# A change to a kernel

A Trainium2 kernel in raw Bass. Each change is traced through the code before it is run; then its result is given, and at the end why.

## The inputs

From the reference program:

~~~python
kernel_name = 'mk_decoder_preln_d2_seqx_r8_d6f03a'
~~~

The reference program's inputs, by name, type and shape:

~~~text
x: float32 [32, 56, 128]
ctx_1024: float32 [32, 1500, 128]
L0_attn_Wq: float32 [128, 128]
L0_attn_Wk: float32 [128, 128]
L0_attn_Wv: float32 [128, 128]
L0_attn_rel_table: float32 [255, 16]
L0_attn_gamma: float32 [128]
L0_attn_beta: float32 [128]
L0_xattn_Wq: float32 [128, 1024]
L0_xattn_bq: float32 [1024]
L0_xattn_Wk: float32 [128, 1024]
L0_xattn_bk: float32 [1024]
L0_xattn_Wv: float32 [128, 1024]
L0_xattn_bv: float32 [1024]
L0_xattn_Wo: float32 [1024, 128]
L0_xattn_bo: float32 [128]
L0_ffn_Wg: float32 [128, 8]
L0_ffn_W1: float32 [8, 128, 512]
L0_ffn_b1: float32 [8, 512]
L0_ffn_W2: float32 [8, 512, 128]
L0_ffn_b2: float32 [8, 128]
L1_attn_k1: float32 [16, 128]
L1_attn_k2: float32 [16, 128]
L1_attn_k3: float32 [16, 128]
L1_attn_a1: float32 [16, 64, 1]
L1_attn_a2: float32 [16, 64, 1]
L1_attn_b1: float32 [16, 64, 1]
L1_attn_b2: float32 [16, 64, 1]
L1_attn_c: float32 [16, 64, 1]
L1_attn_value_weight: float32 [16, 128, 64]
L1_attn_output_weight: float32 [16, 128, 64]
L1_xattn_Wq: float32 [128, 128]
L1_xattn_Wk: float32 [128, 128]
L1_xattn_Wv: float32 [128, 128]
L1_xattn_Wo: float32 [128, 128]
L1_ffn_shared_gate: float32 [256, 128]
L1_ffn_shared_up: float32 [256, 128]
L1_ffn_shared_down: float32 [128, 256]
L1_ffn_gate_w: float32 [8, 128, 256]
L1_ffn_up_w: float32 [8, 128, 256]
L1_ffn_down_w: float32 [8, 256, 128]
L1_ffn_router_w: float32 [8, 128]
L1_ffn_routing_bias: float32 [8]
~~~

## The kernel

This version passes the check below. Parts that the changes do not touch are left out, as marked.

~~~python
import numpy as np
import concourse.bass as bass
from contextlib import ExitStack
from concourse import mybir
ALU = mybir.AluOpType
ACT = mybir.ActivationFunctionType
F32 = mybir.dt.float32
BF16 = mybir.dt.bfloat16
F16 = mybir.dt.float16
I32 = mybir.dt.int32
U32 = mybir.dt.uint32
AX = mybir.AxisListType.X
B, S, D, H = 32, 56, 128, 16
# ... lines 14 to 29 left out
    def wait_ge(self, sem, n):
        if self.had.get(id(sem), 0) < n:
            self.had[id(sem)] = n
            self.e.wait_ge(sem, n)
class Signal:
    def __init__(self, sem, base, step):
        self.sem, self.base, self.step = sem, base, step
# ... lines 37 to 42 left out
        if engine in self.parts:
            self.parts[engine](e, w)
def decoder(nc, a, out):
    with ExitStack() as ctx:
# ... lines 47 to 56 left out
        ps = ctx.enter_context(nc.psum_tensor("ps", [128, 8, 512], F32))
# ... lines 58 to 129 left out
        def final_pe(e, w, k, t, free, banks=(7, 7)):
# ... lines 131 to 139 left out
        free = [None] * 8
# ... lines 141 to 154 left out
        def l0_attn():
# ... lines 156 to 179 left out
            doubled, v_mm, v_cp = signal("doubled", 8), signal("v_mm", 8), signal("v_cp", 8)
# ... lines 181 to 207 left out
            def pe(e, w):
# ... lines 209 to 222 left out
                def project(n):
# ... lines 224 to 231 left out
                    for v in (2 * n, 2 * n + 1):
# ... lines 233 to 239 left out
                        m.then_inc(v_mm.sem, 1)
                        free[bk] = v_cp(v + 1)
# ... lines 242 to 258 left out
                for t in range(NT + 5):
                    if t + 1 < NT:
                        scores(t + 1)
                    if t == 1:
                        w.wait_ge(*v_cp(8))
# ... lines 264 to 300 left out
            def dve(e, w):
                for n in range(6):
# ... lines 303 to 313 left out
                    if n >= 2:
                        w.wait_ge(*par_in(1))
                        for v in (2 * n - 4, 2 * n - 3):
                            w.wait_ge(*v_mm(v + 1))
                            e.tensor_tensor(Vb[0:112, 4 * v:4 * v + 4, :, 0:16],
                                            ps[0:112, 4 + v % 4, :].rearrange("p (b c n) -> p b c n", b=4, c=8),
                                            pm[0:112].rearrange("p (c n) -> p c n", c=8).unsqueeze(1)
                                            .broadcast_to([112, 4, 8, 16]), ALU.mult).then_inc(v_cp.sem, 1)
# ... lines 322 to 403 left out
            def pool(e, w):
# ... lines 405 to 412 left out
                for n in range(5):
# ... lines 414 to 416 left out
                    if n:
                        for v in (2 * n - 2, 2 * n - 1):
                            w.wait_ge(*ln_out(0, 2 * v + 1))
                            if v >= 2:
                                w.wait_ge(*v_mm(v - 1))
# ... lines 422 to 450 left out
        def l0_xattn():
# ... lines 452 to 480 left out
            v_mm, v_cp = signal("v_mm", B), signal("v_cp", B)
# ... lines 482 to 516 left out
            def pe_values(e, w, t):
                wr = wv.rearrange("p (c r d) -> p r c d", c=8, r=2)
                for b in range(2):
# ... lines 520 to 523 left out
                    m.then_inc(v_mm.sem, 1)
                    free[V_BANK + b] = v_cp(2 * t + b + 1)
# ... lines 526 to 538 left out
            def pe(e, w):
# ... lines 540 to 567 left out
                def apply(t):
                    w.wait_ge(*v_cp(2 * t + 2))
# ... lines 570 to 661 left out
            def act_values(e, w, t):
                if t >= 2:
                    w.wait_ge(*applied(t - 1))
                for b in range(2):
                    w.wait_ge(*v_mm(2 * t + b + 1))
                    e.copy(V[0:120, t % 2, b, :], ps[0:120, V_BANK + b, :]).then_inc(v_cp.sem, 1)
# ... lines 668 to 698 left out
            def pool(e, w):
# ... lines 700 to 703 left out
                for t in range(NT + 1):
# ... lines 705 to 724 left out
                    if t + 1 < NT:
                        w.wait_ge(*v_mm(2 * t + 4))
# ... lines 727 to 1192 left out
                    if i in norm_at:
                        w.wait_ge(*routed(2))
                        ln_copy(e, w, 3, norm_at[i], 5)
                stages[3].parts["front_act"](e, w)
            def scatter(e, w, c, n):
                lo, hi = SPLIT[c]
                t, k = divmod(n, 2)
                w.wait_ge(*blank_in(4))
                w.wait_ge(*ln(NX, 2, lo + t))
                w.wait_ge(*sel(NSEL * c + 26))
                e.indirect_dma_start(XS[c], bass.IndirectOffsetOnAxis(IDX[:, lo + t, k:k + 1], 0), XN[:, lo + t, :], None) \
                    .then_inc(scattered[c].sem, 16)
            def gather(e, w, t):
                c, j = divmod(t, 8)
                w.wait_ge(*blank_in(4))
                w.wait_ge(*routed(2))
                for mark in chunk_out(c):
                    w.wait_ge(*mark)
                if c:
                    w.wait_ge(*combined(t - 8))
                for k in range(2):
                    e.indirect_dma_start(xT[:, 256 * j + 128 * k:256 * j + 128 * k + 128], None, YS[c],
                                         bass.IndirectOffsetOnAxis(IDX[:, t, k:k + 1], 0)).then_inc(gathered[j].sem, 16)
            def early_pool(e, w, t, place):
                n = 5 * (t - 12) + place
                if t >= 12 and n < 16:
                    scatter(e, w, 0, n)
            def pool(e, w):
                for n in range(16):
                    scatter(e, w, 1, n)
                for j in range(10):
                    if j >= 2:
                        ln_power(e, w, 3, j - 2)
                    if j < 8:
                        gather(e, w, j)
            return Stage(load=load, prep_pool=prep_pool, early_sp=early_sp, early_pe=early_pe, early_dve=early_dve, early_act=early_act,
                         early_pool=early_pool, sp=sp, pe=pe, dve=dve, act=act, pool=pool, gather=gather, combine=combine,
                         combined=combined, late=lambda: [g(4) for g in gathered], words=place["used"],
                         end=lambda: [y_cp(NI), down_mm(NI), gated(4 * NI), kept(11), w_cp(NI)] + chunk_out(1))
        def l1_attn():
            vw = mem(1024)
            ow = mem(1024).rearrange("p (c n) -> p c n", c=8)
            k3 = mem(48)
            tri = mem(128)
            P1, P2 = PP[:, 0:16], PP[:, 16:32]
            spare = mem(4 * 1024).rearrange("p (i n) -> p i n", i=4)
            z = mem(NT * 48).rearrange("p (t n) -> p t n", t=NT)
            U, O = spare[:, 0:2], spare[:, 2:4]
            Vs = mem(2 * 1024).rearrange("p (i n) -> p i n", i=2)
            O2 = mem(1024)
            den = mem(256).rearrange("p (t n) -> p t n", t=NT)
            OT = mem(2 * 1024).rearrange("p (i c n) -> p i c n", i=2, c=8)
            xT = XT[1]
            p = "L1_attn_"
            loads = [(vw, a[p + "value_weight"]), (ow, a[p + "output_weight"]), (k3, a[p + "k123"]),
                     (tri, a["c_tri"])]
            a1_in = signal("a1_in", len(loads), 16)
            z_mm, v_mm, z_step, z_exp, v_cp, u_mul = (signal(n, c) for n, c in (("z_mm", 2), ("v_mm", 16), ("z_step", 6),
                                                                             ("z_exp", 2), ("v_cp", 16), ("u_mul", 16)))
            runz_mm = signal("runz_mm", 2)
            run_mm, d_step, o_mul, o2_mul, o_add = (signal(n, c) for n, c in (("run_mm", 16), ("d_step", 12), ("o_mul", 16),
                                                                         ("o2_mul", 16), ("o_add", 16)))
            turned, o_cp, projected, joined = signal("turned", 32), signal("o_cp", 32), signal("projected", 16), signal("joined", 16)
            h16 = lambda v: v.rearrange("p (h k) -> p h k", h=16)
            wide = lambda v: v.unsqueeze(2).broadcast_to([128, 16, 64])
            def load(e, w):
                for dst, src in loads:
                    e.dma_start(dst, src).then_inc(a1_in.sem, 16)
            Z_BANK, X_BANK = 2, 7
            F_AT = ((3, 0), (2, 128))
            def factors(e, w, t):
                g, i = divmod(t, 8)
                bk, o = F_AT[g]
                w.wait_ge(*ln_out(3, t))
                if i == 0 and free[bk]:
                    w.wait_ge(*free[bk])
                m = e.matmul(ps[:, bk, o + 48 * i:o + 48 * i + 48], xT[:, 128 * t:128 * t + 128], k3, start=True, stop=True)
                if i == 7:
                    m.then_inc(z_mm.sem, 1)
                    free[bk] = z_step(3 * g + 2)
            def project(e, w, t):
                lhs = xT[:, 128 * t:128 * t + 128]
                w.wait_ge(*ln_out(3, t))
                for bk in range(2):
                    if free[bk]:
                        w.wait_ge(*free[bk])
                    m = e.matmul(ps[:, bk, :], lhs, vw[:, 512 * bk:512 * bk + 512], start=True, stop=True)
                m.then_inc(v_mm.sem, 1)
                free[0] = free[1] = v_cp(t + 1)
            def clip(e, w, g):
                bk, o = F_AT[g]
                zs = ps[:, bk, o:o + 384].rearrange("p (t k) -> p t k", t=8)
                zg = z[:, 8 * g:8 * g + 8]
                w.wait_ge(*tabled(1))
                w.wait_ge(*z_mm(g + 1))
                e.tensor_tensor(zg[:, :, 0:16], zs[:, :, 0:16], P1.unsqueeze(1).broadcast_to([128, 8, 16]), ALU.add) \
                    .then_inc(z_step.sem, 1)
                e.tensor_scalar(zg[:, :, 16:48], zs[:, :, 16:48], 20.0, -20.0, ALU.min, ALU.max).then_inc(z_step.sem, 1)
                w.wait_ge(*z_step(3 * g + 1))
                e.tensor_scalar(zg[:, :, 0:16], zg[:, :, 0:16], 20.0, -20.0, ALU.min, ALU.max).then_inc(z_step.sem, 1)
            def exponent(e, w, g):
                w.wait_ge(*z_step(3 * g + 3))
# ... lines 1295 to 1303 stand in the diff
                dg = den[:, 8 * g:8 * g + 8]
                diag, more = zg[:, :, 16:32], zg[:, :, 32:48]
                s = 6 * g
                w.wait_ge(*z_exp(g + 1))
                w.wait_ge(*p2_exp(1))
                e.tensor_tensor(more, more, P2.unsqueeze(1).broadcast_to([128, 8, 16]), ALU.mult).then_inc(d_step.sem, 1)
                w.wait_ge(*d_step(s + 1))
                w.wait_ge(*runz_mm(g + 1))
                e.tensor_tensor(dg, ps[:, Z_BANK, 0:128].rearrange("p (t n) -> p t n", t=8), more, ALU.mult) \
                    .then_inc(d_step.sem, 1)
                w.wait_ge(*d_step(s + 2))
                e.tensor_tensor(dg, dg, diag, ALU.add).then_inc(d_step.sem, 1)
                w.wait_ge(*d_step(s + 3))
                e.reciprocal(dg, dg).then_inc(d_step.sem, 1)
                w.wait_ge(*d_step(s + 4))
                e.tensor_tensor(diag, diag, dg, ALU.mult).then_inc(d_step.sem, 1)
                e.tensor_tensor(more, more, dg, ALU.mult).then_inc(d_step.sem, 1)
            def front_pe(e, w):
                w.wait_ge(*a1_in(len(loads)))
                for t in range(8):
                    factors(e, w, t)
                project(e, w, 0)
            def front_dve(e, w):
# ... lines 1327 to 1333 stand in the diff
                    w.wait_ge(*z_exp(g + 1))
                    e.matmul(ps[:, Z_BANK, 0:128], tri, z[:, 8 * g:8 * g + 8, 0:16], start=True, stop=True) \
                        .then_inc(runz_mm.sem, 1)
                    free[Z_BANK] = d_step(6 * g + 2)
                def running(t):
                    w.wait_ge(*u_mul(t + 1))
                    for hf in range(2):
                        w.wait_ge(*free[3 + hf])
                        m = e.matmul(ps[:, 3 + hf, :], tri, U[:, t % 2, 512 * hf:512 * hf + 512], start=True, stop=True)
                    m.then_inc(run_mm.sem, 1)
                    free[3] = free[4] = o_mul(t + 1)
                def turn(t):
                    w.wait_ge(*o_add(t + 1))
                    for hf in range(2):
                        if free[5 + hf]:
                            w.wait_ge(*free[5 + hf])
                        for c in range(4):
                            k = 4 * hf + c
                            m = e.transpose(ps[:, 5 + hf, 128 * c:128 * c + 128], O[:, t % 2, 128 * k:128 * k + 128], ident[:, :])
                        m.then_inc(turned.sem, 1)
                        free[5 + hf] = o_cp(2 * t + hf + 1)
                def output(t):
                    w.wait_ge(*free[X_BANK])
                    for c in range(8):
                        w.wait_ge(*o_cp(2 * t + c // 4 + 1))
                        m = e.matmul(ps[:, X_BANK, 0:128], OT[:, t % 2, c, :], ow[:, c, :], start=(c == 0), stop=(c == 7))
                    m.then_inc(projected.sem, 1)
                    free[X_BANK] = joined(t + 1)
                run_factors(0)
                for t in range(1, NT + 4):
                    if t < NT:
                        project(e, w, t)
                    if t <= NT:
                        running(t - 1)
                    if t == 7:
                        run_factors(1)
                    for u in LATE_NORM.get(t - 2, ()):
                        ln_turn(e, w, 3, u, Z_BANK, free)
                    stages[4].parts["early_pe"](e, w, t)
                    if t >= 4:
                        ln_turn(e, w, 4, t - 4, X_BANK, free)
                    if 2 <= t <= NT + 1:
                        turn(t - 2)
                    if 3 <= t <= NT + 2:
                        output(t - 3)
                    if t == 6:
                        for i in range(8, NT):
                            factors(e, w, i)
            LATE_GATHER = {0: (8, 9, 10), 1: (11, 12), 2: (13, 14), 3: (15,)}
            LATE_NORM = {1: (8, 9), 2: (10, 11), 3: (12, 13), 4: (14, 15)}
            def dve(e, w):
                for t in range(NT + 4):
                    if t >= 4:
                        ln_scale(e, w, 4, t - 4)
# ... lines 1388 to 1396 stand in the diff
                    if 0 <= u < NT:
                        if u >= 2:
                            w.wait_ge(*turned(2 * u - 2))
                        w.wait_ge(*run_mm(u + 1))
                        w.wait_ge(*d_step(6 * (u // 8) + 6))
                        e.tensor_tensor(h16(O[:, u % 2]), ps[:, 3:5, :].rearrange("p b (h k) -> p (b h) k", h=8),
                                        wide(z[:, u, 32:48]), ALU.mult).then_inc(o_mul.sem, 1)
                        w.wait_ge(*o_mul(u + 1))
                        w.wait_ge(*o2_mul(u + 1))
                        e.tensor_tensor(O[:, u % 2], O[:, u % 2], O2, ALU.add).then_inc(o_add.sem, 1)
                    u = t - 3
                    if 0 <= u < NT:
                        w.wait_ge(*projected(u + 1))
                        e.tensor_tensor(XR[:, u, :], ps[:, X_BANK, 0:128], XR[:, u, :], ALU.add).then_inc(joined.sem, 1)
                        w.wait_ge(*joined(u + 1))
                        ln_stats(e, w, 4, u)
                    for u in LATE_NORM.get(t - 1, ()):
                        ln_scale(e, w, 3, u)
                    for u in LATE_NORM.get(t, ()):
                        stages[2].parts["combine"](e, w, u)
                        ln_stats(e, w, 3, u)
                    stages[4].parts["early_dve"](e, w, t)
                    if t == 6:
                        clip(e, w, 1)
                    if t == 7:
# ... lines 1422 to 1427 stand in the diff
                        exponent(e, w, 1)
                    for u in LATE_NORM.get(t - 2, ()):
                        ln_copy(e, w, 3, u, Z_BANK)
                    stages[4].parts["early_act"](e, w, t, ("keys", "values"))
                    if t >= 4:
                        w.wait_ge(*stages[2].parts["combined"](8 + (t - 4) // 2))
                        ln_copy(e, w, 4, t - 4, X_BANK)
                    u = t - 2
                    if 0 <= u < NT:
                        if u >= 2:
                            w.wait_ge(*projected(u - 1))
                        for hf in range(2):
                            w.wait_ge(*turned(2 * u + hf + 1))
                            e.copy(OT[:, u % 2, 4 * hf:4 * hf + 4, :], ps[:, 5 + hf, :].rearrange("p (c n) -> p c n", c=4)) \
                                .then_inc(o_cp.sem, 1)
                    stages[4].parts["early_act"](e, w, t, ("high",))
            def pool(e, w):
                between = stages[4].parts["between"]
                for mark in stages[2].parts["end"]():
                    w.wait_ge(*mark)
                for t in range(NT + 3):
                    late = LATE_GATHER.get(t, ())
                    for u in late[:2] if t == 0 else ():
                        stages[2].parts["gather"](e, w, u)
                    for u in LATE_NORM.get(t - 1, ()):
                        ln_power(e, w, 3, u)
                        between.append(ln(INV, 3, u))
                    stages[4].parts["early_pool"](e, w, t, ("total",))
                    if t < NT:
                        w.wait_ge(*v_cp(t + 1))
                        w.wait_ge(*d_step(6 * (t // 8) + 6))
                        if t:
                            w.wait_ge(*o_add(t))
                        e.tensor_tensor(h16(O2), h16(Vs[:, t % 2]), wide(z[:, t, 16:32]), ALU.mult).then_inc(o2_mul.sem, 1)
                        between.append(o2_mul(t + 1))
                    for u in late[2:] if t == 0 else late:
                        stages[2].parts["gather"](e, w, u)
                    if t >= 3:
                        ln_power(e, w, 4, t - 3)
                        between.append(ln(INV, 4, t - 3))
                    if t < 4:
                        stages[4].parts["chore_pool"](e, w, t)
                    stages[4].parts["early_pool"](e, w, t, ("sine", "low"))
            def sp(e, w):
                stages[4].parts["early_sp"](e, w)
            return Stage(load=load, words=place["used"], front_pe=front_pe, front_dve=front_dve, front_act=front_act, sp=sp, pe=pe, dve=dve, act=act, pool=pool,
                         end=lambda: ln_done(4))
        def l1_xattn():
            hm, wo = mem(2), mem(128)
            cq, sq = mem(64), mem(64)
            keys = place["used"]
            slots = lambda n: mem(n * 4 * SK, BF16).rearrange("p (i g k) -> p i g k", i=n, g=4)
            values_of = lambda n: mem(n * NK * 136).rearrange("p (i t g n) -> p i t g n", i=n, t=NK, g=8)
            KSa, Va = slots(3), values_of(2)
            spare = place["used"]
            T0, T1 = (mem(n * 500).rearrange("p (i k) -> p i k", i=n) for n in (2, 3))
            T2 = mem(500)
            Kh, Kl = mem(SK, BF16), mem(SK, BF16)
            Q = XT[1]
            QS = mem(4 * TP, BF16).rearrange("p (g n) -> p g n", g=4)
            Qt = mem(512)
            Qh, Ql = mem(TP, BF16), mem(TP, BF16)
            spare = spare, place["used"]
            passing = stages[2].parts["words"] - SK
            assert place["used"] <= passing
            place["used"] = passing
            C = [mem(SK) for _ in range(3)]
            C = [C[1], C[2], C[0]]
            wq, wqr, wk, wv = (mem(128) for _ in range(4))
            cos, sin = mem(SK), mem(SK)
            tables_end = place["used"]
            assert place["used"] <= ARENA_WORDS - stages[3].parts["words"]
            KSb, Vb = slots(1), values_of(1)
            KS = [KSa[:, 0], KSa[:, 1], KSa[:, 2], KSb[:, 0]]
            V = [Va[:, 0], Va[:, 1], Vb[:, 0]]
            Q0 = mem(3 * 448, BF16).rearrange("p (i g j s) -> p i g j s", i=3, g=4, j=2)
            Q1 = mem(2 * 448, BF16).rearrange("p (i n) -> p i n", i=2)
            NP_ = 4
            Pb = mem(NP_ * 896).rearrange("p (i n) -> p i n", i=NP_)
            mxp = mem(2 * 8 * 3).rearrange("p (i e c) -> p i e c", i=2, e=8)
# ... lines 1508 to 1539 left out
            v_mm, v_cp = signal("xv_mm", 3 * B), signal("xv_cp", 3 * B)
# ... lines 1541 to 1748 left out
            def sp_step(e, w, step):
# ... lines 1750 to 1770 left out
                elif kind == "fetch":
                    w.wait_ge(*k_mm(3 * b - 6))
                    w.wait_ge(*v_mm(3 * b - 6))
                    fetch(e, b, step[2])
                elif kind == "weights":
                    w.wait_ge(*q_step(12))
                    w.wait_ge(*k_mm(3 * B))
                    w.wait_ge(*v_mm(3 * B))
# ... lines 1779 to 1802 left out
            def pe_step(e, w, step):
# ... lines 1804 to 1821 left out
                elif kind == "values":
# ... lines 1823 to 1829 left out
                    m.then_inc(v_mm.sem, 1)
                    free[b1] = v_cp(3 * b + q + 1)
# ... lines 1832 to 1870 left out
                elif kind == "apply":
# ... lines 1872 to 1875 left out
                    w.wait_ge(*v_cp(3 * b + kt // 4 + 1))
# ... lines 1877 to 2000 left out
            def act_step(e, w, step):
# ... lines 2002 to 2016 left out
                elif kind == "values":
# ... lines 2018 to 2021 left out
                    w.wait_ge(*v_mm(3 * b + q + 1))
                    e.copy(V[b % 3][:, 4 * q:4 * q + 4, :, 0:16],
                           ps[:, b1, :].rearrange("p (k g n) -> p k g n", k=4, g=8)).then_inc(v_cp.sem, 1)
# ... lines 2025 to 2800 left out
~~~

## The check

Each version is built for the chip and then run in the instruction-level simulator with its race detector on. The run must end, and the outputs must be finite and agree with the reference within bounds. A version can fail by a data race, a semaphore race, a deadlock, NaN or inf, wrong values, a read of memory that it has not written, or a refusal by the build. The simulator fills memory that was never written with NaN and refuses most reads of bytes that still belong to an earlier tile. The race detector takes semaphore waits and drains, with what follows from them, as order. Queue order serves between TensorE's matmuls and transposes, except in the row-tile case below; on another engine it does not order a compute instruction's write after an earlier compute instruction's read, whatever the distance. It also counts as data races, when nothing orders them, two engines on one PSUM bank and 32-partition quadrant, reads included; two matmuls from different row tiles of one tiling mode into one bank and quadrant; and two Pool instructions in which different Q7 cores both read or both write the same 16 partitions, the cores being counted from each operand's start partition. A wait on an engine's compute instruction covers its earlier compute instructions. Most reads of SBUF or PSUM bytes last written under another tensor's name are refused, padding included.

## Change 1, to the kernel above

~~~diff
--- before.py
+++ after.py
@@ -1295,9 +1295,8 @@
                 e.activation(z[:, 8 * g:8 * g + 8], z[:, 8 * g:8 * g + 8], ACT.Exp, bias=0.0, scale=1.0).then_inc(z_exp.sem, 1)
             def values_out(e, w, t):
                 if t >= 2:
-                    w.wait_ge(*u_mul(t - 1))
                     w.wait_ge(*o2_mul(t - 1))
-                w.wait_ge(*v_mm(t + 1))
+                w.wait_ge(*u_mul(t + 1))
                 e.copy(Vs[:, t % 2].rearrange("p (b n) -> p b n", b=2), ps[:, 0:2, :]).then_inc(v_cp.sem, 1)
             def denominators(e, w, g):
                 zg = z[:, 8 * g:8 * g + 8]
@@ -1327,7 +1326,6 @@
                 clip(e, w, 0)
             def front_act(e, w):
                 exponent(e, w, 0)
-                values_out(e, w, 0)
             def pe(e, w):
                 def run_factors(g):
                     w.wait_ge(*free[Z_BANK])
@@ -1388,9 +1386,10 @@
                     if t < NT:
                         if t >= 2:
                             w.wait_ge(*run_mm(t - 1))
-                        w.wait_ge(*v_cp(t + 1))
+                        w.wait_ge(*v_mm(t + 1))
                         w.wait_ge(*z_exp(t // 8 + 1))
-                        e.tensor_tensor(h16(U[:, t % 2]), h16(Vs[:, t % 2]), wide(z[:, t, 0:16]), ALU.mult).then_inc(u_mul.sem, 1)
+                        e.tensor_tensor(h16(U[:, t % 2]), ps[:, 0:2, :].rearrange("p b (h k) -> p (b h) k", h=8),
+                                        wide(z[:, t, 0:16]), ALU.mult).then_inc(u_mul.sem, 1)
                     if t == 0:
                         denominators(e, w, 0)
                     u = t - 1
@@ -1422,6 +1421,8 @@
                         denominators(e, w, 1)
             def act(e, w):
                 for t in range(1, NT + 4):
+                    if t == 1:
+                        values_out(e, w, 0)
                     if t < NT:
                         values_out(e, w, t)
                     if t == 7:
~~~

### Trace

1. Hunks in order.
- `values_out`: drops `u_mul(t - 1)`, keeps `o2_mul(t - 1)`, and replaces `v_mm(t + 1)` by `u_mul(t + 1)`. ACT, banks 0 and 1, slot `Vs[:, t % 2]`.
- `front_act`: loses `values_out(e, w, 0)`.
- `dve`: the U product waits `v_mm(t + 1)` instead of `v_cp(t + 1)` and reads `ps[:, 0:2, :]` instead of Vs.
- `act`: `values_out(e, w, 0)` runs at the head of t = 1.

2. Is the new operand legal? `ps[:, 0:2, :]` rearranged with h=8 is [128, 16, 64] fp32, matching `h16(U[:, t % 2])` and `wide(...)`. It is the only PSUM input; z and U are in SBUF. The Trainium skill allows VectorE one PSUM tensor input at any element-aligned address. No shape or engine rule is broken.

3. Are both banks written before DVE reads them? `project` writes bank 0, then bank 1, and the second matmul carries `m.then_inc(v_mm.sem, 1)`. For t = 0, `v_mm(1)` covers both. MATMULs complete in program order per the Trainium skill, so one increment suffices. Closed.

4. Can DVE and ACT meet in banks 0 and 1? Both reading one bank and quadrant would be a conflict. For t = 0, DVE reads after v_mm(1) and increments u_mul to 1; ACT waits `u_mul(t + 1)` = 1, then copies. For t = 1, PE waits `free[0]` = v_cp(1), writes, then v_mm(2), u_mul(2), v_cp(2). At t = 15 it is v_mm(16), u_mul(16), v_cp(16). The chain is PE, DVE, ACT, PE, and v_cp implies that the DVE read has ended. Closed by `free[0] = free[1] = v_cp(t + 1)`.

5. Does dropping `u_mul(t - 1)` expose Vs? U no longer reads Vs; the only remaining reader is Pool's `h16(Vs[:, t % 2])`. At t = 2, slot 0 was last read by o2_mul(1), and ACT waits `o2_mul(t - 1)` = 1. At t = 15 it waits o2_mul(14), the reader of t = 13. Pool waits `v_cp(t + 1)` before reading.

6. Is U overwritten early? Slot t % 2 still waits `run_mm(t - 1)`. DVE loses its v_cp wait, which covered ACT's earlier work on memory that U may reuse. At t = 0, `z_exp(1)` remains; that is ACT's last front instruction, so it covers everything ACT did earlier. v_mm(1) covers PE.

7. Is the start cyclic? PE `project(0)` is in `front_pe`; `exponent(0)` stays in `front_act`. DVE t = 0 needs v_mm(1) and z_exp(1), neither of which needs v_cp. Then `denominators(0)` needs runz_mm(1), from `run_factors(0)`, ahead of project(1). ACT t = 1 copies on u_mul(1), releasing PE project(1) and Pool t = 0. The call site of `front_pe` is left out; it needs `ln_out(3, 0..7)`, which puts it late in stage 2.

8. Is the steady loop cyclic? ACT t now needs u_mul(t+1), hence DVE t-1 finished. DVE t-1 waits:
- `run_mm(t - 1)` for u = t-2: PE t-1, whose project(t-1) needs v_cp(t-1), from ACT t-2.
- `o2_mul(t - 1)`: Pool t-2, needing v_cp(t-1) and o_add(t-2).
- `projected(t - 3)`: PE t-1 output(t-4), needing o_cp from ACT t-2 and `free[X_BANK]` from ACT t-1's ln_copy.
None reaches ACT t. At DVE t itself, `ln_scale(4, t-4)` precedes the product and needs ln_power from Pool t-1, whose product needs v_cp(t), from ACT t-1. Also earlier.

9. What of the special trips? DVE 4 combines tiles 14 and 15; gather 15 sits in Pool 3 after o2_mul(4), which needs v_cp(4) from ACT 3. At t = 6, `clip(1)` needs PE 6 factors, which need ln_copy of ACT 6; that follows u_mul(7) at DVE 6's head, before clip. At t = 7, ACT's `exponent(1)` follows u_mul(8), which precedes `denominators(1)` in DVE 7. No cycle.

10. Semaphore counts: u_mul 16, v_cp 16 (t = 0 once, then 1 to 15). v_mm is incremented by PE alone and v_cp by ACT alone here. Moving the first increment within the ACT queue keeps its order. Stage 4's `early_dve` and `early_act` bodies are left out; a dependence of early_dve(t-1) on early_act(t) would now cycle, but no printed line shows one.

11. The riskiest new access is DVE's read of banks 0 and 1 beside ACT's copy, closed by `w.wait_ge(*u_mul(t + 1))`. The tighter ACT-to-DVE coupling is the remaining risk, and every printed wait points backward. The forecast is that it passes.

Verdict before the run: it passes the check (chance of passing: 84 in 100).

### Result

The version passed the check.

## Why change 1 passed

A near version failed with a data race:

~~~text
PsumBankConflict: PSUM bank conflict (core 0): DVE READ(ps) and the earlier Activation READ(ps) both use PSUM bank 0, partitions 0-31, and nothing orders them: the earlier instruction is Activation instruction #415 and engine DVE is only synchronized with Activation instructions through #414.
Prior Instruction I-20343 : ACT TensorCopy wait:S[v_mm]>=41 out=[dt.float32@ARENA_set+36464:[[45600, 128], [1, 1024]]] in=[dt.float32@ps_set:[[4096, 128], [1, 1024]]]  update:S[v_cp]++1
[cut]
~~~

From that version to this one:

~~~diff
--- before.py
+++ after.py
@@ -1274,6 +1274,4 @@
                 lhs = xT[:, 128 * t:128 * t + 128]
                 w.wait_ge(*ln_out(3, t))
-                if t:
-                    w.wait_ge(*v_cp(t))
                 for bk in range(2):
                     if free[bk]:
@@ -1281,5 +1279,5 @@
                     m = e.matmul(ps[:, bk, :], lhs, vw[:, 512 * bk:512 * bk + 512], start=True, stop=True)
                 m.then_inc(v_mm.sem, 1)
-                free[0] = free[1] = u_mul(t + 1)
+                free[0] = free[1] = v_cp(t + 1)
             def clip(e, w, g):
                 bk, o = F_AT[g]
@@ -1299,5 +1297,5 @@
                 if t >= 2:
                     w.wait_ge(*o2_mul(t - 1))
-                w.wait_ge(*v_mm(t + 1))
+                w.wait_ge(*u_mul(t + 1))
                 e.copy(Vs[:, t % 2].rearrange("p (b n) -> p b n", b=2), ps[:, 0:2, :]).then_inc(v_cp.sem, 1)
             def denominators(e, w, g):
@@ -1329,5 +1327,4 @@
             def front_act(e, w):
                 exponent(e, w, 0)
-                values_out(e, w, 0)
             def pe(e, w):
                 def run_factors(g):
@@ -1425,4 +1422,6 @@
             def act(e, w):
                 for t in range(1, NT + 4):
+                    if t == 1:
+                        values_out(e, w, 0)
                     if t < NT:
                         values_out(e, w, t)
~~~

The easiest place to break is PSUM banks 0 and 1, which DVE's product and ACT's copy now both read. The Trainium skill counts two engines on one bank and quadrant as a collision, reads included, and the check's rules and the message say the same.

`w.wait_ge(*u_mul(t + 1))` in `values_out` starts the copy only after DVE's read of the same trip has finished. `free[0] = free[1] = v_cp(t + 1)` then holds PE's next `project` until the copy ends, and so until both reads end.

The near version had `w.wait_ge(*v_mm(t + 1))` there, so one matmul increment released both readers. Its message names I-20343, an ACT copy of 1024 columns waiting `S[v_mm]>=41`. The two earlier `v_mm` signals count 8 and B = 32, so 41 is `v_mm(1)` of this stage, the copy of t = 0. DVE was synchronized only through Activation #414. That is likely `exponent(0)`, reached by `z_exp`, with #415 the copy. The DVE instruction is cut off, and is likely the U product of t = 0. The near version's `u_mul` release for PE guarded the rewrite of the banks against DVE's read, not one read against the other.

On a chip. No chip run of this version is shown, and a pass in the simulator leaves that open.

The trace in hindsight. The forecast was right. Step 4 decided it: PE, DVE, ACT, PE in turn on banks 0 and 1, with step 3 covering both matmuls by one increment. Recounted, 16 increments each of `u_mul` and `v_cp` hold, as do the trips in steps 5, 8 and 9: `o2_mul(14)` belongs to t = 13, and gather 15 sits in Pool 3 behind `v_cp(4)`. Step 7 leaned on the unprinted call site of `front_pe`, and step 10 on the unprinted `early_dve` and `early_act`; the pass settles both doubts about a cycle for the simulator.

To carry over. When a second engine starts reading a PSUM bank that another engine also reads, check that one reader waits for the other's completion, not just for the matmul, and that the bank's next writer waits for the last reader.
